# A change to a kernel

A Trainium2 kernel in raw Bass. Each change is traced through the code before it is run; then its result is given, and at the end why.

## The inputs

From the reference program:

~~~python
kernel_name = 'mk_decoder_preln_d1_seqx_r8_05e152'
~~~

The reference program's inputs, by name, type and shape:

~~~text
x: float32 [32, 128, 128]
ctx_1024: float32 [32, 128, 128]
L0_attn_w_qkv: float32 [384, 128]
L0_attn_w_out: float32 [128, 128]
L0_xattn_Wq: float32 [128, 128]
L0_xattn_bq: float32 [128]
L0_xattn_Wk: float32 [128, 128]
L0_xattn_bk: float32 [128]
L0_xattn_Wv: float32 [128, 128]
L0_xattn_bv: float32 [128]
L0_xattn_Wo: float32 [128, 128]
L0_xattn_bo: float32 [128]
L0_ffn_gate_w: float32 [128, 8]
L0_ffn_w1: float32 [8, 128, 512]
L0_ffn_w2: float32 [8, 512, 128]
~~~

## The kernel

This version passes the check below. Parts that the changes do not touch are left out, as marked.

~~~python
import math
from itertools import zip_longest
import numpy as np
import concourse.bass as bass
from concourse import mybir
P = 128
B = 32
HEADS, HD = 16, 8
BLK = 32
NBLK = P // BLK
# ... lines 11 to 18 stand in the diff
MASKED = -1e30
E, F, TOPK = 8, 512, 2
FC = F // P
TOKENS = B * P
CAP = TOKENS + P
ROW = P + 4
BLOCKS = (TOKENS * TOPK + E * (P - 1)) // P
# ... lines 26 to 41 stand in the diff
    c[:, C_IDENT:C_IDENT + P] = np.eye(P)
    inv = (1.0 / np.float32(10000.0) ** (np.arange(0, HD, 2, dtype=np.float32) / np.float32(HD))).astype(np.float32)
    ang = (np.arange(P, dtype=np.float32)[:, None] * inv[None, :]).astype(np.float32)
    cos, sin = np.cos(ang).astype(np.float32), np.sin(ang).astype(np.float32)
# ... lines 46 to 69 stand in the diff
        c[p, C_REGION:C_REGION + E] = np.arange(E) * CAP
    return c
def build(nc, x_in, ctxT_in, consts_in, wself_in, wcross_in, cols_in, rows_in, gate_in, w1_in, w2_in, out):
    from contextlib import ExitStack
    F32, BF16, I32, U32 = mybir.dt.float32, mybir.dt.bfloat16, mybir.dt.int32, mybir.dt.uint32
    ALU, ACT, AX = mybir.AluOpType, mybir.ActivationFunctionType, mybir.AxisListType
    ctx = ExitStack()
    with ctx:
        def sb(name, shape, dt=F32):
            return ctx.enter_context(nc.sbuf_tensor(name, shape, dt))
        def pb(name):
            return ctx.enter_context(nc.psum_tensor(name, [P, 512], F32))
        def sem(name):
            return ctx.enter_context(nc.semaphore(name))
# ... lines 84 to 89 left out
        cols = sb("cols", [P, 2])
        rows = sb("rows", [P, 2 * P])
        gate = sb("gate", [P, E])
        w1 = sb("w1", [P, E * F])
# ... lines 94 to 100 stand in the diff
        mean_var = sb("mean_var", [P, 2, 2])
        eps = sb("eps", [P, 1])
# ... lines 103 to 106 left out
        xnT = sb("xnT", [P, 2, P])
        ctxT = sb("ctxT", [P, 2, P])
# ... lines 109 to 129 stand in the diff
        logits = sb("logits", [P, 2, E])
        top = sb("top", [P, 2, 8])
        top_at = sb("top_at", [P, 2, 8], U32)
        top_atf = sb("top_atf", [P, 2, TOPK])
# ... lines 134 to 148 left out
        skip = sb("skip", [P, E])
        past = sb("past", [P, 2, E])
# ... lines 151 to 158 stand in the diff
        gotT = sb("gotT", [P, 2, P])
# ... lines 160 to 166 stand in the diff
        s_consts, s_wself, s_w = sem("constants_loaded"), sem("self_weights_loaded"), sem("weights_loaded")
        s_moe_w = sem("expert_weights_loaded")
        s_const = sem("constants_made")
        s_zero = sem("buffers_cleared")
        s_ctx = [sem(f"ctx_loaded{i}") for i in range(2)]
        s_stats, s_mv, s_ve, s_rstd = sem("stats_made"), sem("mean_var_made"), sem("var_eps_made"), sem("rstd_made")
        s_xn, s_xTraw, s_xT = sem("xn_made"), sem("xT_in_psum"), sem("xT_made")
        s_bo = sem("bo_added")
# ... lines 175 to 182 stand in the diff
        s_aTraw, s_aT, s_proj, s_res = sem("attT_in_psum"), sem("attT_made"), sem("proj_in_psum"), sem("x_updated")
        s_st3, s_xn3, s_x3Traw, s_x3T = sem("stats3_made"), sem("xn3_made"), sem("x3T_in_psum"), sem("x3T_made")
        s_rows, s_gate, s_ratio = sem("rows_filled"), sem("gate_in_psum"), sem("ratio_made")
        s_choose, s_onehot, s_placed = sem("choosing_steps"), sem("onehot_made"), sem("places_in_psum")
        s_place, s_slot, s_begun = sem("placing_steps"), sem("slots_made"), sem("begin_moved")
# ... lines 188 to 196 left out
        s_sum, s_sum_pool, s_out = sem("results_added"), sem("results_added_by_pool"), sem("out_written")
        block = ctx.enter_context(nc.Block())
        def cv(at, n):
            return consts[:, at:at + n]
# ... lines 201 to 214 stand in the diff
        LAST = (B, B + 5)
        def emit(*steps_at_once):
# ... lines 217 to 233 left out
        def runs(h, c, lead):
            return not isinstance(h, int) or 0 <= c + lead < B
        def wait(eng, s, value):
            if not isinstance(value, int) or value > 0:
                eng.wait_ge(s, value)
        def plain(eng):
            eng.sem_inc(s_plain, 1)
# ... lines 241 to 256 left out
        def _(sp):
# ... lines 258 to 281 left out
            for t in range(B // CH):
                if t in POOL_CHUNKS:
                    sp.wait_ge(s_sum_pool, TOPK * (POOL_CHUNKS.index(t) + 1))
                else:
                    sp.wait_ge(s_sum, TOPK * (DVE_CHUNKS.index(t) + 1))
                sp.dma_start(ov[:, t * CH:(t + 1) * CH, :], xs[:, t * CH:(t + 1) * CH, :]).then_inc(s_out, 16)
            sp.wait_ge(s_out, 16 * (B // CH))
# ... lines 289 to 518 stand in the diff
                if not own and runs(h, c, 4):
                    nc.gpsimd.wait_ge(s_xn, count(4) + 1)
                    nc.gpsimd.tensor_tensor(x_of(TURN * h + (c + 4)), x_of(TURN * h + (c + 4)), rows[:, P:2 * P], ALU.add).then_inc(s_bo, 1)
                yield
# ... lines 523 to 536 left out
            def add_result(h, c):
                if runs(h, c, -1):
                    n = TURN * h + (c - 1 + base)
                    nc.vector.wait_ge(s_proj, n + 1)
                    if not own:
                        nc.vector.wait_ge(s_bo, n - base + 1)
                    nc.vector.tensor_tensor(x_of(TURN * h + (c - 1)), x_of(TURN * h + (c - 1)), p_proj, ALU.add).then_inc(s_res, 1)
            def normalise(h, c):
                norm_now, norm3_now = runs(h, c, 4), not own and runs(h, c, -2)
                if norm_now or norm3_now:
                    n = TURN * h + (c + 4 + base)
                    nc.vector.wait_ge(s_rstd, n + 1)
                    nc.vector.wait_ge(s_mv, n + 1)
                    if norm_now:
                        wait(nc.vector, s_xTraw, n - 1)
                        nc.vector.tensor_scalar(xn[:, c % 2, :], x_of(TURN * h + (c + 4)), mean_var[:, 0, 0:1], rstd[:, 0:1],
                                                    ALU.subtract, ALU.mult).then_inc(s_xn, 1)
                    if norm3_now:
                        wait(nc.vector, s_rows, TURN * h + (c - 5))
                        nc.vector.tensor_scalar(xn3[:, (c - 2) % 4, :], x_of(TURN * h + (c - 2)), mean_var[:, 1, 0:1], rstd[:, 1:2],
                                                    ALU.subtract, ALU.mult).then_inc(s_xn3, 1)
            def turn_qk(h, c):
                if not runs(h, c, 2):
                    return
# ... lines 561 to 570 stand in the diff
                def at(lead):
# ... lines 572 to 620 stand in the diff
                    wait(nc.vector, s_rstd, n)
                    if runs(h, c, 5):
                        if own and isinstance(h, int) and c == -1:
# ... lines 624 to 630 left out
                    if runs(h, c, 5):
                        nc.vector.wait_ge(s_stats, n + 1)
                        plain(nc.vector)
                        a = nc.vector.bn_aggr(mean_var[:, 0, :], stats[:, 0, :])
                    if not own and runs(h, c, -1):
                        nc.vector.wait_ge(s_st3, at(-1) + 1)
# ... lines 637 to 645 stand in the diff
        def choosing(h, c):
            if c % 2 == 0 and runs(h, c, -4):
                return True, TURN // 2 * h + (c - 4) // 2
            return False, None
        def placing(h, c):
            if c % 2 == 1 and runs(h, c, -5):
                return True, TURN // 2 * h + (c - 5) // 2
            return False, None
        def route_pe(h, c):
# ... lines 655 to 660 stand in the diff
                    wait(nc.tensor, s_choose, CHOOSE_STEPS * (TURN // 2 * h + (c - 5) // 2) + 1)
                t = (c - 3) % 2
                nc.tensor.matmul(p_logits[:, t * E:(t + 1) * E], x3T[:, :], gate[:, :], start=True, stop=True).then_inc(s_gate, 1)
            now, pair = placing(h, c)
            if now:
                nc.tensor.wait_ge(s_onehot, pair + 1)
                mm = nc.tensor.matmul(p_place, before_bf[:, :], onehot[:, :, :].rearrange("p g e -> p (g e)"), start=True, stop=False,
                                      skip_group_check=True)
                for g in range(2 * TOPK):
                    mm = nc.tensor.matmul(p_place[:, (g + 1) * E:], ones_bf[:, :],
# ... lines 671 to 680 left out
        def route_act(h, c):
            if runs(h, c, -2):
                n = TURN * h + (c - 2)
                nc.scalar.wait_ge(s_x3Traw, n + 1)
                wait(nc.scalar, s_gate, n)
                nc.scalar.copy(x3T[:, :], p_x3T).then_inc(s_x3T, 1)
# ... lines 687 to 856 left out
        def read_rows(h, c, lead, first=None):
# ... lines 858 to 909 left out
        def expert_pool(h, c, _):
            n = U * h + c
            if block_there(h, c, -1):
                slot = (c - 1) % U
                nc.gpsimd.wait_ge(s_y, n)
                plain(nc.gpsimd)
                nc.gpsimd.indirect_dma_start(out=results, out_offset=bass.IndirectOffsetOnAxis(ap=result_at[:, slot:slot + 1], axis=0),
                                             in_=weighted[:, slot, :], in_offset=None,
                                             bounds_check=TOPK * TOKENS - 1, oob_is_err=False).then_inc(s_back[slot], 16)
        kinds = [attention(0), attention(1)]
        @block.tensor
        def _(pe):
# ... lines 922 to 928 stand in the diff
            expert_steps(pe, expert_pe)
# ... lines 930 to 938 stand in the diff
            send_pads(act, range(E // 2, E))
            act.wait_ge(s_tab, 1)
            expert_steps(act, expert_act)
        @block.gpsimd
        def _(pool):
# ... lines 944 to 950 stand in the diff
        @block.vector
        def _(dve):
            nc.vector.memset(eps[:, :], EPS).then_inc(s_const, 1)
# ... lines 954 to 971 stand in the diff
            for t in range(2):
                for k in range(TOPK):
                    nc.vector.tensor_scalar(result_no[:, t, k:k + 1], rowno, float(k * TOKENS + t * P), None, ALU.add).then_inc(s_const, 1)
# ... lines 975 to 986 left out
    qkv, wo = f(i["L0_attn_w_qkv"]), f(i["L0_attn_w_out"])
    half = np.arange(P).reshape(HEADS, 2, HD // 2)[:, ::-1].reshape(-1)
    q, k, v = qkv[0:P], qkv[P:2 * P], qkv[2 * P:]
    order = np.concatenate([np.arange(b * BLK, (b + 1) * BLK) for b in BLOCK_ORDER])
# ... lines 991 to 1013 left out
~~~

## The check

Each version is built for the chip and then run in the instruction-level simulator with its race detector on. The run must end, and the outputs must be finite and agree with the reference within bounds. A version can fail by a data race, a semaphore race, a deadlock, NaN or inf, wrong values, a read of memory that it has not written, or a refusal by the build. The simulator fills memory that was never written with NaN and refuses most reads of bytes that still belong to an earlier tile.

## Change 1, to the kernel above

~~~diff
--- before.py
+++ after.py
@@ -11,8 +11,10 @@
 G = 4
 NG = HEADS // G
 WIN = 2 * BLK
-PAIRS = HEADS // 2
-VC = 2 * HD + 2
+CHUNKS = 2 * NG
+VD = HD + 1
+VROW = G * VD
+HALF = NG // 2
 SELF_WINDOW, CROSS_WINDOW = 32, 16
 SCALE = 1.0 / math.sqrt(HD)
 EPS = 1e-5
@@ -26,16 +28,14 @@
 U = 8
 C_IDENT = 0
 C_COS = C_IDENT + P
-C_SIN = C_COS + 2 * P
-C_MASKS = C_SIN + 2 * P
-C_HEAD = C_MASKS + 2 * WIN
-C_GROUP = C_HEAD + G
-C_BEFORE = C_GROUP + NG
+C_SIN = C_COS + P
+C_MASKS = C_SIN + P
+C_HEAD = C_MASKS + 4 * WIN
+C_BEFORE = C_HEAD + G
 C_IOTA = C_BEFORE + P
 C_ROWNO = C_IOTA + E
 C_REGION = C_ROWNO + 1
 C_END = C_REGION + E
-KEYS_OF = [(0, None), (0, 1), (2, 1), (2, 3)]
 BLOCK_ORDER = (0, 2, 1, 3)
 def shape_constants():
     c = np.zeros((P, C_END), np.float32)
@@ -46,24 +46,20 @@
     feat = np.arange(P) % HD
     cosT = cos.T[feat % (HD // 2)]
     sinT = sin.T[feat % (HD // 2)] * np.where(feat < HD // 2, -1.0, 1.0)[:, None]
-    order = np.concatenate([np.arange(b * BLK, (b + 1) * BLK) for b in BLOCK_ORDER])
-    c[:, C_COS:C_COS + P], c[:, C_COS + P:C_COS + 2 * P] = cosT, cosT[:, order]
-    c[:, C_SIN:C_SIN + P], c[:, C_SIN + P:C_SIN + 2 * P] = sinT, sinT[:, order]
-    for q in range(P):
-        for slot in range(2):
-            block = KEYS_OF[q // BLK][slot]
-            for k in range(BLK):
-                if block is None:
-                    own, cross = False, k < min(q + 1, CROSS_WINDOW - 1 - q)
+    c[:, C_COS:C_COS + P], c[:, C_SIN:C_SIN + P] = cosT, sinT
+    for first in range(2):
+        for q in range(BLK):
+            for k in range(WIN):
+                key, at = k - BLK, q
+                if first and key < 0:
+                    own, cross = False, k < min(at + 1, CROSS_WINDOW - 1 - at)
                 else:
-                    key = block * BLK + k
-                    own = key <= q and q - key < SELF_WINDOW
-                    cross = key <= q and q - key < CROSS_WINDOW and key - (q - CROSS_WINDOW + 1) <= q
+                    own = key <= at and at - key < SELF_WINDOW
+                    cross = key <= at and at - key < CROSS_WINDOW and (not first or key - (at - CROSS_WINDOW + 1) <= at)
                 for n, allowed in enumerate((own, cross)):
-                    c[q, C_MASKS + n * WIN + slot * BLK + k] = 0.0 if allowed else MASKED
+                    c[q::BLK, C_MASKS + (2 * n + first) * WIN + k] = 0.0 if allowed else MASKED
     for p in range(P):
         c[p, C_HEAD + (p // HD) % G] = 1.0
-        c[p, C_GROUP + p // (G * HD)] = 1.0
         c[p, C_BEFORE + p + 1:C_BEFORE + P] = 1.0
         c[p, C_IOTA:C_IOTA + E] = np.arange(E)
         c[p, C_ROWNO] = p
@@ -94,7 +90,7 @@
         w2 = sb("w2", [P, E * F])
         ident_bf = sb("ident_bf", [P, P], BF16)
         minus_ident_bf = sb("minus_ident_bf", [P, P], BF16)
-        masks_bf = sb("masks_bf", [P, 2 * WIN], BF16)
+        masks_bf = sb("masks_bf", [P, 2, 2, WIN], BF16)
         ones_bf = sb("ones_bf", [P, P], BF16)
         before_bf = sb("before_bf", [P, P], BF16)
         stats = sb("stats", [P, 2, 6])
@@ -109,21 +105,22 @@
         turned_cos = sb("turned_cos", [P, 2, P])
         turned_sin = sb("turned_sin", [P, 2, P])
         qk = sb("qk", [P, 2, P])
-        q_groups = sb("q_groups", [P, NG, P])
-        k_heads = sb("k_heads", [P, G, P + BLK])
+        k_heads = sb("k_heads", [P, G, BLK + P])
         shift = sb("shift", [P, HEADS], BF16)
-        peak = sb("peak", [P, HEADS])
-        lowered = sb("lowered", [P, HEADS, WIN])
-        probs = sb("probs", [P, HEADS * WIN])
-        probsT = sb("probsT", [P, PAIRS, P])
-        values = sb("values", [P, 4, NBLK, PAIRS, VC])
-        inv_sum = sb("inv_sum", [P, PAIRS, 2])
+        probs = sb("probs", [P, 2, 2, HEADS // 2, BLK])
+        probsT = sb("probsT", [P, CHUNKS, P])
+        values = sb("values", [P, 4, NBLK + 1, NG, G, VD])
+        inv_sum = sb("inv_sum", [P, HEADS, 1])
+        bvcol = sb("bvcol", [P, 1])
+        bv_out = sb("bv_out", [P, P])
         att = sb("att", [P, P])
         attT = sb("attT", [P, P])
-        p_scores = [pb("p_scores0"), pb("p_scores1")]
-        p_probsT = [pb("p_probsT0"), pb("p_probsT1")]
-        p_qk, p_v, p_att, p_misc = pb("p_qk"), pb("p_v"), pb("p_att"), pb("p_misc")
-        p_xT, p_attT, p_proj = p_misc[:, 0:P], p_misc[:, P:2 * P], p_misc[:, 2 * P:3 * P]
+        p_scores = ctx.enter_context(nc.psum_tensor("p_scores", [P, HEADS, P], F32))
+        p_probsT, p_qk, p_v_bank, p_att_bank = pb("p_probsT"), pb("p_qk"), pb("p_v_bank"), pb("p_att_bank")
+        p_v, p_xT, p_x3T, p_bvo = [p_v_bank[:, i * P:(i + 1) * P] for i in range(4)]
+        p_att, p_attT, p_proj = p_att_bank[:, 0:NG * VROW], p_att_bank[:, 160:160 + P], p_att_bank[:, 288:288 + P]
+        p_logits, p_place = p_att_bank[:, 416:416 + 2 * E], p_att_bank[:, 432:432 + (2 * TOPK + 1) * E]
+        p_total = p_place[:, 2 * TOPK * E:]
         row = sb("row", [P, 4, TOPK, ROW])
         xn3 = sb("xn3", [P, 4, P])
         x3T = sb("x3T", [P, P])
@@ -151,8 +148,7 @@
         block_sum = sb("block_sum", [P, 2])
         block_f = sb("block_f", [P, 2])
         block_tab = sb("block_tab", [P, 2, BLOCKS], I32)
-        p_x3T, p_block = p_qk[:, 3 * P:4 * P], p_probsT[0][:, 0:2 * P]
-        p_logits, p_place, p_total = p_att[:, 160:160 + 2 * E], p_att[:, 192:192 + (2 * TOPK + 1) * E], p_att[:, 192 + 2 * TOPK * E:192 + (2 * TOPK + 1) * E]
+        p_block = p_probsT[:, 0:2 * P]
         got = sb("got", [P, U, ROW])
         w1_now = sb("w1_now", [P, 2, F])
         w2_now = sb("w2_now", [P, 2, F])
@@ -160,7 +156,9 @@
         hidden = sb("hidden", [P, 2, F])
         weighted = sb("weighted", [P, U, P])
         result_at = sb("result_at", [P, U], U32)
-        p_gotT, p_hidden, p_y = [p_misc[:, 0:P], p_qk[:, 0:P]], p_scores, [p_att[:, 0:P], p_v[:, 0:P]]
+        p_hidden = [p_scores[:, i * G:(i + 1) * G, :].rearrange("p g k -> p (g k)") for i in range(2)]
+        p_gotT = [p_scores[:, i * G, :] for i in range(2, 4)]
+        p_y = [p_att_bank[:, 0:P], p_v]
         CH = 4
         back = sb("back", [P, B // CH, TOPK, CH, P])
         s_x = [sem(f"x_loaded{i}") for i in range(2)]
@@ -175,8 +173,7 @@
         s_qkraw, s_rot, s_qk = sem("qk_in_psum"), sem("rotary_parts"), sem("qk_made")
         s_spread = sem("qk_spread")
         s_scores, s_max, s_shifted = sem("scores_made"), sem("max_made"), sem("scores_shifted")
-        s_masked = sem("scores_masked_by_dve")
-        s_grouped = sem("q_grouped")
+        s_rows_w, s_bvo, s_bvo_sb, s_bias = sem("bias_rows_loaded"), sem("bv_out_in_psum"), sem("bv_out_made"), sem("out_bias_made")
         s_probs, s_pTraw, s_pT = sem("probs_made"), sem("probsT_in_psum"), sem("probsT_made")
         s_vraw, s_v = sem("v_in_psum"), sem("v_made")
         s_attraw, s_inv, s_att = sem("att_in_psum"), sem("sums_inverted"), sem("att_made")
@@ -201,14 +198,10 @@
         def x_of(n):
             return x[:, bass.ts(n, P)]
         ident = cv(C_IDENT, P)
-        def key_step(j):
-            first, second = KEYS_OF[j]
-            at = BLOCK_ORDER.index(first)
-            return at, (NBLK if second is None else BLOCK_ORDER.index(second)) - at
-        def pair_of_blocks(tile, j):
-            at, step = key_step(j)
-            v = tile.rearrange("p h (b k) -> p h b k", k=BLK)
-            return v[:, :, at:at + step + 1:step, :]
+        def natural(tile):
+            return tile.rearrange("p (lo hi k) -> p hi lo k", lo=2, k=BLK)
+        def group_cols(tile, g):
+            return tile.rearrange("p (r g d) -> p r g d", g=G, d=HD)[:, :, g, :]
         FIRST = -5
         TURN = 4
         LOOP_FROM = (2, 8)
@@ -289,230 +282,242 @@
         def attention(kind):
             base = B * kind
             own = kind == 0
-            act_groups = 3 if own else 2
             w = wself if own else wcross
             wq, wqr, wk, wkr, wv, wo = (
                 [w[:, i * P:(i + 1) * P] for i in range(6)] if own
                 else [w[:, 0:P], None, w[:, P:2 * P], None, w[:, 2 * P:3 * P], w[:, 3 * P:4 * P]])
-            def dve_masks(half):
-                return own and half == 1
             def exists(h, c, lead):
                 return not isinstance(h, int) or 0 <= base + c + lead < 2 * B
-            def take_values(eng, h, c):
-                if runs(h, c, 2):
-                    n = TURN * h + (c + 2 + base)
-                    slot = (c + 2) % 4
-                    eng.wait_ge(s_vraw, n + 1)
-                    wait(eng, s_attraw, n - 3)
-                    if n_is_first(n):
-                        eng.wait_ge(s_zero, 3)
-                    for t in range(2):
-                        for key_slot in range(2):
-                            lo = t * WIN + key_slot * BLK
-                            for v in range(2):
-                                js = [j for j in range(NBLK) if KEYS_OF[j][key_slot] == 2 * v + key_slot]
-                                src = p_v[lo:lo + BLK, v * P:(v + 1) * P].rearrange("p (m t d) -> p m t d", t=2, d=HD)[:, :, t, :]
-                                src = src.unsqueeze(1).to_broadcast([BLK, len(js), PAIRS, HD])
-                                dst = values[lo:lo + BLK, slot, js[0]:js[-1] + 1, :, t * HD:(t + 1) * HD]
-                                if own:
-                                    a = nc.scalar.copy(dst, src)
-                                else:
-                                    bv = rows[lo:lo + BLK, 0:P].rearrange("p (m t d) -> p m t d", t=2, d=HD)[:, :, t, :]
-                                    a = nc.vector.tensor_tensor(dst, src, bv.unsqueeze(1).to_broadcast([BLK, len(js), PAIRS, HD]), ALU.add)
-                    a.then_inc(s_v, 1)
-            def project(h, c):
-                if runs(h, c, -1):
-                    n = TURN * h + (c - 1 + base)
-                    nc.tensor.wait_ge(s_aT, n + 1)
-                    nc.tensor.matmul(p_proj, attT[:, :], wo, start=True, stop=True).then_inc(s_proj, 1)
+            def folds_bias(h, c):
+                return not own and isinstance(h, int) and c == FIRST
             def pe_step(h, c):
                 def at(lead):
                     return TURN * h + (c + lead)
                 def count(lead):
                     return TURN * h + (c + lead + base)
+                def v_bank_read():
+                    if isinstance(h, int) and base + c == B + FIRST + 1:
+                        nc.tensor.wait_ge(s_bvo_sb, 1)
+                    if exists(h, c, 1):
+                        wait(nc.tensor, s_v, count(1) + 1)
+                    if exists(h, c, 2):
+                        wait(nc.tensor, s_xT, count(2) + 1)
+                    if not own and runs(h, c, -3):
+                        nc.tensor.wait_ge(s_x3T, at(-3) + 1)
                 if runs(h, c, 1):
                     n = count(1)
-                    for r in range(NG):
-                        half = r // 2
-                        if r % 2 == 0:
-                            if n_of_self(n):
-                                wait(nc.tensor, s_masked if half else s_shifted, n if half else 2 * n - 1)
-                            else:
-                                wait(nc.tensor, s_probs, 2 * n - 1 + half)
-                            if not dve_masks(half):
-                                nc.tensor.matmul(p_scores[half][:, :], ident_bf[:, :],
-                                                 masks_bf[:, kind * WIN:(kind + 1) * WIN].unsqueeze(1).to_broadcast([P, HEADS // 2, WIN]),
+                    for half in range(2):
+                        wait(nc.tensor, s_probs, 2 * n - 1 + half)
+                        plain(nc.tensor)
+                        for r in range(2 * half, 2 * half + 2):
+                            for j in range(NBLK):
+                                nc.tensor.matmul(p_scores[j * BLK:(j + 1) * BLK, r * G:(r + 1) * G, 0:WIN],
+                                                 ident_bf[r * BLK:(r + 1) * BLK, r * BLK:(r + 1) * BLK],
+                                                 masks_bf[r * BLK:(r + 1) * BLK, kind, int(j == 0), :].unsqueeze(1).to_broadcast([BLK, G, WIN]),
                                                  start=True, stop=False, skip_group_check=True)
-                        if r == 0:
-                            nc.tensor.wait_ge(s_spread, n + 1)
-                            nc.tensor.wait_ge(s_grouped, n + 1)
-                        for j in range(NBLK):
-                            out_ = p_scores[r // 2][j * BLK:(j + 1) * BLK, (r % 2) * G * WIN:(r % 2 + 1) * G * WIN]
-                            mm = nc.tensor.matmul(out_, q_groups[:, r, j * BLK:(j + 1) * BLK],
-                                                  pair_of_blocks(k_heads[:, :, :], j),
-                                                  start=dve_masks(r // 2), stop=dve_masks(r // 2) or r % 2 == 1, skip_group_check=True)
-                        if r % 2 == 1:
-                            mm.then_inc(s_scores, 1)
+                    nc.tensor.wait_ge(s_spread, n + 1)
+                    plain(nc.tensor)
+                    for half in range(2):
+                        for r in range(2 * half, 2 * half + 2):
+                            for j in range(NBLK):
+                                mm = nc.tensor.matmul(p_scores[j * BLK:(j + 1) * BLK, r * G:(r + 1) * G, 0:WIN],
+                                                      qk[r * BLK:(r + 1) * BLK, 0, j * BLK:(j + 1) * BLK],
+                                                      k_heads[r * BLK:(r + 1) * BLK, :, j * BLK:j * BLK + WIN],
+                                                      start=False, stop=False, skip_group_check=True)
+                        mm.then_inc(s_scores, 1)
+                yield
+                if runs(h, c, 2):
+                    n = count(2)
+                    nc.tensor.wait_ge(s_xT, n + 1)
+                    wait(nc.tensor, s_qk, n)
+                    tokens = xnT[:, (c + 2) % 2, :]
+                    if own:
+                        nc.tensor.matmul(p_qk[:, 0:P], wq, tokens, start=True, stop=True)
+                        nc.tensor.matmul(p_qk[:, P:2 * P], wk, tokens, start=True, stop=True)
+                        nc.tensor.matmul(p_qk[:, 2 * P:3 * P], wqr, tokens, start=True, stop=True)
+                        nc.tensor.matmul(p_qk[:, 3 * P:4 * P], wkr, tokens, start=True, stop=True).then_inc(s_qkraw, 1)
+                    else:
+                        slot = (c + 2) % 2
+                        nc.tensor.matmul(p_qk[:, 0:P], wq, tokens, start=True, stop=True)
+                        nc.tensor.wait_ge(s_ctx[slot], 8 * TURN * h + 16 * ((c + 2) // 2 + 1))
+                        nc.tensor.matmul(p_qk[:, P:2 * P], wk, natural(ctxT[:, slot, :]), start=True, stop=True).then_inc(s_qkraw, 1)
                 yield
                 if runs(h, c, -1):
                     n = count(-1)
                     nc.tensor.wait_ge(s_att, n + 1)
                     wait(nc.tensor, s_aT, n)
                     wait(nc.tensor, s_res, n)
-                    if exists(h, c, 2):
-                        nc.tensor.wait_ge(s_xT, count(2) + 1)
                     nc.tensor.transpose(p_attT, att[:, :], ident).then_inc(s_aTraw, 1)
-                yield
-                if runs(h, c, 2):
-                    n = count(2)
-                    nc.tensor.wait_ge(s_xT, n + 1)
-                    wait(nc.tensor, s_qk, n)
-                    if not own and runs(h, c, -3):
-                        nc.tensor.wait_ge(s_x3T, at(-3) + 1)
-                    q_tokens = xnT[:, (c + 2) % 2, :].rearrange("p (lo hi k) -> p hi lo k", lo=2, k=BLK)
-                    if own:
-                        nc.tensor.matmul(p_qk[:, 0:P], wq, q_tokens, start=True, stop=True)
-                        nc.tensor.matmul(p_qk[:, P:2 * P], wk, xnT[:, (c + 2) % 2, :], start=True, stop=True)
-                        nc.tensor.matmul(p_qk[:, 2 * P:3 * P], wqr, q_tokens, start=True, stop=True)
-                        nc.tensor.matmul(p_qk[:, 3 * P:4 * P], wkr, xnT[:, (c + 2) % 2, :], start=True, stop=True).then_inc(s_qkraw, 1)
-                    else:
-                        slot = (c + 2) % 2
-                        nc.tensor.matmul(p_qk[:, 0:P], wq, q_tokens, start=True, stop=True)
-                        nc.tensor.wait_ge(s_ctx[slot], 8 * TURN * h + 16 * ((c + 2) // 2 + 1))
-                        nc.tensor.matmul(p_qk[:, P:2 * P], wk, ctxT[:, slot, :], start=True, stop=True).then_inc(s_qkraw, 1)
-                yield
-                if own:
-                    project(h, c)
-                else:
-                    route_pe(h, c)
                 yield
                 if runs(h, c, 0):
                     n = count(0)
-                    for m in range(PAIRS):
-                        if m % 4 == 0:
-                            nc.tensor.wait_ge(s_probs, 2 * n + 1 + m // 4)
-                            wait(nc.tensor, s_pT, 2 * n - 1 + m // 4)
-                        mm = nc.tensor.transpose(p_probsT[m // 4][:, (m % 4) * P:(m % 4 + 1) * P],
-                                                 probs[:, m * P:(m + 1) * P], ident)
-                        if m % 4 == 3:
-                            mm.then_inc(s_pTraw, 1)
-                if not own:
-                    project(h, c)
-                yield
-                if runs(h, c, 2):
-                    n = count(2)
-                    wait(nc.tensor, s_v, n)
-                    src = xnT[:, (c + 2) % 2, :] if own else ctxT[:, (c + 2) % 2, :]
-                    for v in range(2):
-                        for quarter in range(4):
-                            pos = BLOCK_ORDER.index(2 * v + quarter % 2)
-                            mm = nc.tensor.matmul(p_v[quarter * BLK:(quarter + 1) * BLK, v * P:(v + 1) * P],
-                                                  src[:, pos * BLK:(pos + 1) * BLK], wv, start=True, stop=True)
-                    mm.then_inc(s_vraw, 1)
-                yield
-                if not own and runs(h, c, 1):
+                    nc.tensor.wait_ge(s_probs, 2 * n + 1)
+                    wait(nc.tensor, s_pT, 2 * n)
+                    turn_probs(0).then_inc(s_pTraw, 1)
+                yield
+                if runs(h, c, 1):
                     n = count(1)
                     for half in range(2):
                         nc.tensor.wait_ge(s_max, 2 * n + 1 + half)
-                        mm = nc.tensor.matmul(p_scores[half][:, :], minus_ident_bf[:, :],
-                                              shift[:, half * 8:half * 8 + 8].unsqueeze(2).to_broadcast([P, 8, WIN]),
-                                              start=False, stop=True, skip_group_check=True)
+                        for r in range(2 * half, 2 * half + 2):
+                            mm = nc.tensor.matmul(p_scores[:, r * G:(r + 1) * G, 0:WIN], minus_ident_bf[:, :],
+                                                  shift[:, r * G:(r + 1) * G].unsqueeze(2).to_broadcast([P, G, WIN]),
+                                                  start=False, stop=True, skip_group_check=True)
                         mm.then_inc(s_shifted, 1)
                 yield
+                if runs(h, c, -1):
+                    nc.tensor.wait_ge(s_aT, count(-1) + 1)
+                if not own:
+                    route_pe(h, c)
+                if runs(h, c, -1):
+                    nc.tensor.matmul(p_proj, attT[:, :], wo, start=True, stop=True).then_inc(s_proj, 1)
+                yield
+                if runs(h, c, 0):
+                    n = count(0)
+                    nc.tensor.wait_ge(s_probs, 2 * n + 2)
+                    nc.tensor.wait_ge(s_pT, 2 * n + 1)
+                    turn_probs(1).then_inc(s_pTraw, 1)
+                yield
+                if runs(h, c, 2):
+                    v_bank_read()
+                    src = xnT[:, (c + 2) % 2, :] if own else ctxT[:, (c + 2) % 2, :]
+                    for b in range(NBLK):
+                        pos = b if own else BLOCK_ORDER.index(b)
+                        for g in range(G):
+                            mm = nc.tensor.matmul(p_v[g * BLK:(g + 1) * BLK, b * BLK:(b + 1) * BLK],
+                                                  src[:, pos * BLK:(pos + 1) * BLK], group_cols(wv, g), start=True, stop=True)
+                    mm.then_inc(s_vraw, 1)
+                if not own and runs(h, c, -2):
+                    n = at(-2)
+                    v_bank_read()
+                    nc.tensor.wait_ge(s_xn3, n + 1)
+                    nc.tensor.transpose(p_x3T, xn3[:, (c - 2) % 4, :], ident).then_inc(s_x3Traw, 1)
                 if runs(h, c, 3):
                     n = count(3)
+                    v_bank_read()
                     nc.tensor.wait_ge(s_xn, n + 1)
-                    wait(nc.tensor, s_xT, n)
-                    wait(nc.tensor, s_res, count(0) if exists(h, c, -1) else 0)
                     nc.tensor.transpose(p_xT, xn[:, (c + 3) % 2, :], ident).then_inc(s_xTraw, 1)
-                yield
-                if not own and runs(h, c, -2):
-                    n = at(-2)
-                    nc.tensor.wait_ge(s_xn3, n + 1)
-                    wait(nc.tensor, s_x3T, n)
-                    if runs(h, c, 2):
-                        nc.tensor.wait_ge(s_qk, count(2) + 1)
-                    nc.tensor.transpose(p_x3T, xn3[:, (c - 2) % 4, :], ident).then_inc(s_x3Traw, 1)
+                if folds_bias(h, c):
+                    v_bank_read()
+                    nc.tensor.matmul(p_bvo, bvcol[:, 0:1].to_broadcast([P, P]), wo, start=True, stop=True).then_inc(s_bvo, 1)
                 yield
                 if runs(h, c, 0):
                     n = count(0)
                     slot = c % 4
                     nc.tensor.wait_ge(s_v, n + 1)
                     wait(nc.tensor, s_att, n)
+                    wait(nc.tensor, s_res, n)
                     if not own:
                         route_bank(nc.tensor, h, c)
-                    for m in range(PAIRS):
-                        if m % 4 == 0:
-                            nc.tensor.wait_ge(s_pT, 2 * n + 1 + m // 4)
-                        for j in range(NBLK):
-                            mm = nc.tensor.matmul(p_att[j * BLK:(j + 1) * BLK, m * VC:(m + 1) * VC],
-                                                  probsT[:, m, j * BLK:(j + 1) * BLK], values[:, slot, j, m, :],
-                                                  start=True, stop=True)
+                    for r in range(NG):
+                        if r % HALF == 0:
+                            nc.tensor.wait_ge(s_pT, 2 * n + 1 + r // HALF)
+                        for ks in range(2):
+                            for j in range(NBLK):
+                                mm = nc.tensor.matmul(p_att[j * BLK:(j + 1) * BLK, r * VROW:(r + 1) * VROW],
+                                                      probsT[:, 4 * (r // HALF) + 2 * ks + r % HALF, j * BLK:(j + 1) * BLK],
+                                                      values[:, slot, j + ks, r, :, :],
+                                                      start=(ks == 0), stop=(ks == 1), skip_group_check=True)
                     mm.then_inc(s_attraw, 1)
+            def turn_probs(half):
+                for i in range(CHUNKS // 2):
+                    ks, r = i // 2, i % 2
+                    mm = nc.tensor.transpose(p_probsT[:, i * P:(i + 1) * P],
+                                             probs[:, half, ks, r * G:(r + 1) * G, :].rearrange("p g k -> p (g k)"), ident)
+                return mm
             def act_step(h, c):
+                def at(lead):
+                    return TURN * h + (c + lead)
                 def count(lead):
                     return TURN * h + (c + lead + base)
+                def v_bank_written():
+                    if isinstance(h, int) and base + c == B + FIRST:
+                        nc.scalar.wait_ge(s_bvo, 1)
+                    if exists(h, c, 2):
+                        wait(nc.scalar, s_vraw, count(2) + 1)
+                    if exists(h, c, 3):
+                        wait(nc.scalar, s_xTraw, count(3) + 1)
+                    if not own and runs(h, c, -2):
+                        nc.scalar.wait_ge(s_x3Traw, at(-2) + 1)
+                def copy_probsT(half):
+                    n = count(0)
+                    nc.scalar.wait_ge(s_pTraw, 2 * n + 1 + half)
+                    nc.scalar.copy(probsT[:, 4 * half:4 * half + 4, :],
+                                   p_probsT[:, :].rearrange("p (m q) -> p m q", q=P)).then_inc(s_pT, 1)
+                def exponent(half):
+                    n = count(1)
+                    nc.scalar.wait_ge(s_shifted, 2 * n + 1 + half)
+                    wait(nc.scalar, s_pTraw, 2 * n - 1 + half)
+                    nc.scalar.activation(probs[:, half, :, :, :].rearrange("p s h k -> p h s k"),
+                                         p_scores[:, half * 8:half * 8 + 8, 0:WIN].rearrange("p h (s k) -> p h s k", s=2),
+                                         ACT.Exp, scale=SCALE).then_inc(s_probs, 1)
+                if not own and runs(h, c, 2):
+                    n = count(2)
+                    nc.scalar.wait_ge(s_qkraw, n + 1)
+                    wait(nc.scalar, s_spread, n)
+                    wait(nc.scalar, s_scores, 2 * n)
+                    nc.scalar.activation(qk[:, 1, :], p_qk[:, P:2 * P], ACT.Identity, bias=cols[:, 1:2])
+                    nc.scalar.activation(qk[:, 0, :], p_qk[:, 0:P], ACT.Identity, bias=cols[:, 0:1]).then_inc(s_qk, 1)
+                yield
                 if runs(h, c, -1):
                     n = count(-1)
                     nc.scalar.wait_ge(s_aTraw, n + 1)
                     wait(nc.scalar, s_proj, n)
                     nc.scalar.copy(attT[:, :], p_attT).then_inc(s_aT, 1)
                 yield
-                if not own and runs(h, c, 2):
-                    n = count(2)
-                    nc.scalar.wait_ge(s_qkraw, n + 1)
-                    wait(nc.scalar, s_spread, n)
-                    nc.scalar.activation(qk[:, 1, :], p_qk[:, P:2 * P], ACT.Identity, bias=cols[:, 1:2])
-                    nc.scalar.activation(qk[:, 0, :], p_qk[:, 0:P], ACT.Identity, bias=cols[:, 0:1]).then_inc(s_qk, 1)
-                yield
                 if runs(h, c, 0):
-                    n = count(0)
-                    wait(nc.scalar, s_attraw, n)
-                    for half in range(2):
-                        nc.scalar.wait_ge(s_pTraw, 2 * n + 1 + half)
-                        nc.scalar.copy(probsT[:, 4 * half:4 * half + 4, :],
-                                       p_probsT[half][:, :].rearrange("p (m q) -> p m q", q=P)).then_inc(s_pT, 1)
+                    wait(nc.scalar, s_attraw, count(0))
+                    copy_probsT(0)
+                yield
+                if runs(h, c, 1):
+                    exponent(0)
+                yield
+                if runs(h, c, 0):
+                    copy_probsT(1)
+                yield
+                if runs(h, c, 1):
+                    exponent(1)
+                yield
+                if runs(h, c, 3):
+                    n = count(3)
+                    v_bank_written()
+                    wait(nc.scalar, s_vraw, n - 1)
+                    nc.scalar.copy(xnT[:, (c + 3) % 2, :], p_xT).then_inc(s_xT, 1)
+                if not own and runs(h, c, -2):
+                    v_bank_written()
+                    wait(nc.scalar, s_gate, at(-2))
+                    nc.scalar.copy(x3T[:, :], p_x3T).then_inc(s_x3T, 1)
                 if runs(h, c, 2):
                     n = count(2)
-                    nc.scalar.wait_ge(s_qk, n + 1)
-                    wait(nc.scalar, s_scores, 2 * n)
-                    for r in range(act_groups):
-                        a = nc.scalar.activation(q_groups[:, r, :], qk[:, 0, :], ACT.Identity, scale=cv(C_GROUP + r, 1))
-                    a.then_inc(s_grouped, 1)
-                yield
-                if runs(h, c, 1):
-                    n = count(1)
-                    for half in range(2):
-                        nc.scalar.wait_ge(s_shifted, 2 * n + 1 + half)
-                        wait(nc.scalar, s_pTraw, 2 * n - 1 + half)
-                        nc.scalar.activation(probs[:, half * 512:half * 512 + 512],
-                                             lowered[:, half * 8:half * 8 + 8, :].rearrange("p h k -> p (h k)") if own else p_scores[half][:, :],
-                                             ACT.Exp, scale=SCALE).then_inc(s_probs, 1)
-                yield
-                if runs(h, c, 3):
-                    n = count(3)
-                    nc.scalar.wait_ge(s_xTraw, n + 1)
-                    wait(nc.scalar, s_vraw, n - 1)
-                    nc.scalar.copy(xnT[:, (c + 3) % 2, :].rearrange("p (lo hi k) -> p lo hi k", lo=2, k=BLK),
-                                   p_xT.rearrange("p (hi lo k) -> p lo hi k", lo=2, k=BLK)).then_inc(s_xT, 1)
-                if own:
-                    take_values(nc.scalar, h, c)
-                else:
+                    slot = (c + 2) % 4
+                    v_bank_written()
+                    wait(nc.scalar, s_attraw, n - 3)
+                    if n_is_first(n):
+                        nc.scalar.wait_ge(s_zero, 6)
+                    for g in range(G):
+                        lo = g * BLK
+                        a = nc.scalar.copy(values[lo:lo + BLK, slot, 1:, :, g, 0:HD],
+                                           p_v[lo:lo + BLK, :].rearrange("p (b r d) -> p b r d", b=NBLK, d=HD))
+                    a.then_inc(s_v, 1)
+                if folds_bias(h, c):
+                    v_bank_written()
+                    nc.scalar.copy(bv_out[:, :], p_bvo).then_inc(s_bvo_sb, 1)
+                if not own:
                     fill_rows(h, c)
-                    route_act(h, c)
                     ratio_act(h, c)
             def pool_step(h, c):
                 def count(lead):
                     return TURN * h + (c + lead + base)
+                if folds_bias(h, c):
+                    nc.gpsimd.wait_ge(s_bvo_sb, 1)
+                    nc.gpsimd.tensor_tensor(rows[:, P:2 * P], rows[:, P:2 * P], bv_out[:, :], ALU.add).then_inc(s_bias, 1)
+                    nc.gpsimd.wait_ge(s_bias, 1)
                 if runs(h, c, 2):
                     n = count(2)
                     nc.gpsimd.wait_ge(s_qk, n + 1)
                     wait(nc.gpsimd, s_scores, 2 * n)
-                    nc.gpsimd.tensor_tensor(k_heads[:, :, 0:P], qk[:, 1:2, :].to_broadcast([P, G, P]),
-                                            cv(C_HEAD, G).unsqueeze(2).to_broadcast([P, G, P]), ALU.mult)
-                    nc.gpsimd.tensor_tensor(q_groups[:, act_groups:, :], qk[:, 0:1, :].to_broadcast([P, NG - act_groups, P]),
-                                            cv(C_GROUP + act_groups, NG - act_groups).unsqueeze(2).to_broadcast([P, NG - act_groups, P]),
-                                            ALU.mult).then_inc(s_spread, 1)
+                    nc.gpsimd.tensor_tensor(k_heads[:, :, BLK:], qk[:, 1:2, :].to_broadcast([P, G, P]),
+                                            cv(C_HEAD, G).unsqueeze(2).to_broadcast([P, G, P]), ALU.mult).then_inc(s_spread, 1)
                 if not own and (not isinstance(h, int) or c <= B):
                     route_pool(h, c, [c - 6])
                 yield
@@ -561,10 +566,10 @@
                 n = TURN * h + (c + 2 + base)
                 nc.vector.wait_ge(s_qkraw, n + 1)
                 wait(nc.vector, s_spread, n)
-                wait(nc.vector, s_grouped, n)
+                wait(nc.vector, s_scores, 2 * n)
                 pq = p_qk[:, :].rearrange("p (t f k) -> p t f k", t=2, f=2)
-                nc.vector.tensor_tensor(turned_cos[:, :, :], pq[:, 0], cv(C_COS, 2 * P).rearrange("p (f k) -> p f k", f=2), ALU.mult)
-                nc.vector.tensor_tensor(turned_sin[:, :, :], pq[:, 1], cv(C_SIN, 2 * P).rearrange("p (f k) -> p f k", f=2), ALU.mult).then_inc(s_rot, 1)
+                nc.vector.tensor_tensor(turned_cos[:, :, :], pq[:, 0], cv(C_COS, P).unsqueeze(1).to_broadcast([P, 2, P]), ALU.mult)
+                nc.vector.tensor_tensor(turned_sin[:, :, :], pq[:, 1], cv(C_SIN, P).unsqueeze(1).to_broadcast([P, 2, P]), ALU.mult).then_inc(s_rot, 1)
                 nc.vector.wait_ge(s_rot, n + 1)
                 nc.vector.tensor_tensor(qk[:, :, :], turned_cos[:, :, :], turned_sin[:, :, :], ALU.add).then_inc(s_qk, 1)
             def dve_step(h, c):
@@ -572,49 +577,20 @@
                     return TURN * h + (c + lead)
                 def count(lead):
                     return TURN * h + (c + lead + base)
-                if own and not runs(h, c, 1):
-                    normalise(h, c)
-                    turn_qk(h, c)
-                    add_result(h, c)
                 if runs(h, c, 1):
                     n = count(1)
                     for half in range(2):
-                        if own and half == 1:
-                            normalise(h, c)
-                            turn_qk(h, c)
-                            add_result(h, c)
                         nc.vector.wait_ge(s_scores, 2 * n + 1 + half)
                         wait(nc.vector, s_shifted, 2 * n - 1 + half)
-                        scores = p_scores[half][:, :].rearrange("p (h k) -> p h k", k=WIN)
-                        if dve_masks(half):
-                            wait(nc.vector, s_probs, 2 * n - 1 + half)
-                            nc.vector.tensor_tensor(lowered[:, half * 8:half * 8 + 8, :], scores,
-                                                    cv(C_MASKS + kind * WIN, WIN).unsqueeze(1).to_broadcast([P, 8, WIN]), ALU.add).then_inc(s_masked, 1)
-                            nc.vector.wait_ge(s_masked, n + 1)
-                            scores = lowered[:, half * 8:half * 8 + 8, :]
-                        nc.vector.tensor_reduce((peak if own else shift)[:, half * 8:half * 8 + 8], scores, AX.X, ALU.max).then_inc(s_max, 1)
-                        if own:
-                            nc.vector.wait_ge(s_max, 2 * n + 1 + half)
-                            wait(nc.vector, s_probs, 2 * n - 1 + half)
-                            nc.vector.tensor_tensor(lowered[:, half * 8:half * 8 + 8, :], scores,
-                                                    peak[:, half * 8:half * 8 + 8].unsqueeze(2).to_broadcast([P, 8, WIN]), ALU.subtract).then_inc(s_shifted, 1)
+                        nc.vector.tensor_reduce(shift[:, half * 8:half * 8 + 8], p_scores[:, half * 8:half * 8 + 8, 0:WIN],
+                                                AX.X, ALU.max).then_inc(s_max, 1)
+                if own:
+                    turn_qk(h, c)
+                add_result(h, c)
+                normalise(h, c)
                 if not own:
-                    normalise(h, c)
-                    add_result(h, c)
                     route_dve_bank(h, c)
-                    take_values(nc.vector, h, c)
                     route_dve(h, c)
-                yield
-                if runs(h, c, 0):
-                    n = count(0)
-                    nc.vector.wait_ge(s_attraw, n + 1)
-                    pairs = p_att[:, 0:PAIRS * VC].rearrange("p (m v) -> p m v", v=VC)
-                    nc.vector.reciprocal(inv_sum[:, :, :], pairs[:, :, 2 * HD:VC]).then_inc(s_inv, 1)
-                    nc.vector.wait_ge(s_inv, n + 1)
-                    wait(nc.vector, s_aTraw, n)
-                    nc.vector.tensor_tensor(att[:, :].rearrange("p (m t d) -> p m t d", t=2, d=HD),
-                                            pairs[:, :, 0:2 * HD].rearrange("p m (t d) -> p m t d", t=2),
-                                            inv_sum[:, :, :].unsqueeze(3).to_broadcast([P, PAIRS, 2, HD]), ALU.mult).then_inc(s_att, 1)
                 yield
                 if runs(h, c, 5) or (not own and runs(h, c, -1)):
                     n = count(5)
@@ -637,9 +613,17 @@
                         plain(nc.vector)
                         a = nc.vector.bn_aggr(mean_var[:, 1, :], stats[:, 1, :])
                     a.then_inc(s_mv, 1)
+                yield
+                if runs(h, c, 0):
+                    n = count(0)
+                    nc.vector.wait_ge(s_attraw, n + 1)
+                    heads = p_att.rearrange("p (h v) -> p h v", v=VD)
+                    nc.vector.reciprocal(inv_sum[:, :, :], heads[:, :, HD:VD]).then_inc(s_inv, 1)
+                    nc.vector.wait_ge(s_inv, n + 1)
+                    wait(nc.vector, s_aTraw, n)
+                    nc.vector.tensor_tensor(att[:, :].rearrange("p (h d) -> p h d", d=HD), heads[:, :, 0:HD],
+                                            inv_sum[:, :, :].to_broadcast([P, HEADS, HD]), ALU.mult).then_inc(s_att, 1)
             return pe_step, act_step, pool_step, dve_step
-        def n_of_self(n):
-            return (n.max_val if not isinstance(n, int) else n) <= B
         def n_is_first(n):
             return isinstance(n, int) and n == 0
         CHOOSE_STEPS, PLACE_STEPS = 6, 8
@@ -655,6 +639,8 @@
             n = TURN * h + (c - 3)
             if runs(h, c, -3):
                 nc.tensor.wait_ge(s_x3T, n + 1)
+                if isinstance(h, int) and c > B:
+                    nc.tensor.wait_ge(s_res, 2 * B)
                 if c % 2 == 0:
                     wait(nc.tensor, s_begun, TURN // 2 * h + (c - 4) // 2)
                 else:
@@ -922,7 +908,7 @@
             pe.wait_ge(s_consts, 16)
             pe.wait_ge(s_wself, 16)
             pe.wait_ge(s_const, 8)
-            pe.wait_ge(s_zero, 4)
+            pe.wait_ge(s_zero, 10)
             attend(pe, kinds[0][0], kinds[1][0])
             pe.wait_ge(s_slot, B // 2)
             table_pe()
@@ -930,9 +916,10 @@
         @block.scalar
         def _(act):
             act.dma_start(consts[:, :], consts_in).then_inc(s_consts, 16)
+            act.dma_start(rows[:, :], rows_in.partition_broadcast(P)).then_inc(s_rows_w, 16)
             act.dma_start(wcross[:, :], wcross_in).then_inc(s_w, 16)
             act.dma_start(cols[:, :], cols_in).then_inc(s_w, 16)
-            act.dma_start(rows[:, :], rows_in.partition_broadcast(P)).then_inc(s_w, 16)
+            act.dma_start(bvcol[:, :], rows_in[0:P].rearrange("(p o) -> p o", o=1)).then_inc(s_w, 16)
             act.dma_start(gate[:, :], gate_in).then_inc(s_w, 16)
             attend(act, kinds[0][1], kinds[1][1])
             nc.scalar.activation(hidden[0:1, 0, 0:1], eps[0:1, 0:1], ACT.Gelu)
@@ -944,7 +931,14 @@
             nc.gpsimd.memset(k_heads[:, :, :], 0.0).then_inc(s_zero, 1)
             pool.wait_ge(s_consts, 16)
             pool.wait_ge(s_const, 8)
-            pool.wait_ge(s_zero, 4)
+            pool.wait_ge(s_zero, 6)
+            pool.wait_ge(s_rows_w, 16)
+            for g in range(G):
+                lo = g * BLK
+                nc.gpsimd.tensor_scalar(values[lo:lo + BLK, :, 0, :, g, 0:HD],
+                                        group_cols(rows[lo:lo + BLK, 0:P], g).unsqueeze(1).to_broadcast([BLK, 4, NG, HD]),
+                                        -1.0, None, ALU.mult).then_inc(s_zero, 1)
+            pool.wait_ge(s_zero, 10)
             attend(pool, kinds[0][2], kinds[1][2])
             expert_steps(pool, expert_pool)
             add_results(pool, nc.gpsimd, POOL_CHUNKS, s_sum_pool)
@@ -954,18 +948,18 @@
             nc.vector.memset(minus_half[:, :], -0.5).then_inc(s_const, 1)
             nc.vector.memset(ones_bf[:, :], 1.0).then_inc(s_const, 1)
             nc.vector.memset(onehot[:, 2 * TOPK:, :], 0.0).then_inc(s_const, 1)
-            nc.vector.memset(values[:, :, :, :, :], 0.0).then_inc(s_zero, 1)
+            nc.vector.memset(values[:, :, :, :, :, :], 0.0).then_inc(s_zero, 1)
             dve.wait_ge(s_zero, 2)
-            every = values[:, :, :, :, :].rearrange("p s j m v -> p (s j m) v")
-            nc.vector.memset(every[0:WIN, :, 2 * HD:2 * HD + 1], 1.0).then_inc(s_zero, 1)
-            nc.vector.memset(every[WIN:P, :, 2 * HD + 1:VC], 1.0).then_inc(s_zero, 1)
+            every = values[:, :, :, :, :, :].rearrange("p s b r g v -> p (s b r) g v")
+            for g in range(G):
+                nc.vector.memset(every[g * BLK:(g + 1) * BLK, :, g, HD:VD], 1.0).then_inc(s_zero, 1)
             nc.vector.memset(mean_var[:, :, :], 1.0)
             nc.vector.memset(row[:, :, :, P + 2:ROW], 0.0)
             nc.vector.memset(pad_row[:, :], 0.0).then_inc(s_pads, 1)
             dve.wait_ge(s_consts, 16)
             nc.vector.tensor_copy(ident_bf[:, :], ident).then_inc(s_const, 1)
             nc.vector.tensor_scalar(minus_ident_bf[:, :], ident, -1.0, None, ALU.mult).then_inc(s_const, 1)
-            nc.vector.tensor_copy(masks_bf[:, :], cv(C_MASKS, 2 * WIN)).then_inc(s_const, 1)
+            nc.vector.tensor_copy(masks_bf[:, :, :, :].rearrange("p n f k -> p (n f k)"), cv(C_MASKS, 4 * WIN)).then_inc(s_const, 1)
             nc.vector.tensor_copy(before_bf[:, :], cv(C_BEFORE, P)).then_inc(s_const, 1)
             nc.vector.tensor_copy(begin[:, :], cv(C_REGION, E)).then_inc(s_const, 1)
             rowno = consts[:, C_ROWNO:C_ROWNO + 1]
~~~

### Trace

1. Hunks, in order.
- Constants: CHUNKS=8, VD=9, VROW=36, HALF=2. The consts columns are re-laid: C_COS and C_SIN take P each, C_MASKS takes 4*WIN, C_GROUP goes.
- Masks: indexed by (kind, first) and repeated over the four quadrants.
- SBUF: `q_groups`, `peak`, `lowered` go; `values` becomes [P,4,5,4,4,9]; `bvcol`, `bv_out` arrive.
- PSUM: one `p_scores` of [P,16,128], `p_probsT`, `p_qk`, `p_v_bank`, `p_att_bank`; the router and expert views move.
- Semaphores: `s_masked`, `s_grouped` go; `s_rows_w`, `s_bvo`, `s_bvo_sb`, `s_bias` arrive.
- PE, ACT, Pool and DVE steps are rewritten, `route_pe` gains a wait, and the preambles change the `s_zero` counts and `s_w` loads.

2. Space. `p_scores` holds 16*128*4 = 8192 bytes, four banks; the other four tiles take one each, so eight of eight. Four heads fill one 2 KiB bank, so group r is bank r. In `p_att_bank` the ranges are 0:144, 160:288, 288:416, 416:432 and 432:472, all disjoint. SBUF loses 2048+4096 bytes of `q_groups` and `lowered` and gains 2304 in `values` plus about 500, so it shrinks.

3. Do masks and scores land properly? For r=3, j=0: lhsT `ident_bf[96:128, 96:128]`, rhs `masks_bf[96:128, kind, 1, :]`, output partitions 0:32, bank 3. Rows `c[q::BLK, ...]` hold the same mask in each quadrant. Each (bank, quadrant) gets one start=True and then one score matmul with start=False, which adds. The Trainium skill's PSUM page warns against different row tiles writing one bank at once; bank r gets only row tile r here. The K=128 shift matmul to that bank comes after `s_max`, hence after the scores finished.

4. Window content. Score columns for block j are `k_heads[..., j*32:j*32+64]`, keys block j-1 then j, because real keys begin at column BLK and the first 32 stay zero from the memset. The mask uses key=k-32, which matches. For j>0 the dropped clause was key <= 2q-15, always true for q>=32 with key<=q. For j=0 padding keeps `k < min(at+1, 15-at)`. Equivalent.

5. Probabilities and values. `turn_probs(half)` chunk i has ks=i//2, r=i%2, copied to `probsT[4*half+i]`; the reader uses `4*(r//2)+2*ks+r%2`. For r=3, ks=1 both give 7. Partitions are (g,k), and `values[g*32.., slot, 1:, :, g, 0:8]` receives `p_v` columns (b r d), made from `group_cols(wv, g)`, head 4r+g. Index j+ks picks block j-1 or j. Output column r*36+g*9+v is h*9+v, as `heads` reads. Within bank × quadrant j the order is ks=0 start, ks=1 add, then the next r; nothing starts between the two halves of a group.

6. Does the folded bias survive padding? Real values carry no bv; index 0 holds -bv and a 1 for the sum. After normalising, wo times (att + bv) gives padding zero value, as before. Self attention multiplies -bv by exp of -1e30, zero. `p_bvo` is sum over k of bv[k]*wo[k,n] on every row, added to `rows[:, P:2P]` with `s_bias` awaited before the first bo add at c=-4.

7. Token order. `xnT` is now natural; cos and sin are natural; ctx keys go through `natural`, turning stored 0,2,1,3 into 0..3; ctx values use `BLOCK_ORDER.index(b)`. Consistent.

8. `s_zero`: values memset 1, k_heads memset 1, four ones memsets make 6; Pool adds four only after waiting 6, so ACT's wait for 6 cannot be met early. PE waits 10. `s_w` stays at four DMAs of 16. `rows` is used by Pool only, after `s_rows_w`. Where PE waits on `s_w` before `wo` and `bvcol` at cross c=-5 is in left-out lines.

9. V bank, all written by PE and read by ACT. Take global step 29: own V of 31 waits `s_v`>=31, `s_xT`>=32; the cross xT of 32 waits the same. ACT then waits `s_vraw`>=32, `s_xTraw`>=33 before its first read. At step 27 PE writes V 29, xT 30, then bvo; ACT waits `s_bvo`; at 28 PE waits `s_bvo_sb`. At cross c=30, `exists(1)` gives `s_v`>=64, covering the last V. x3T of n waits `s_x3T`>=n. No overlap found.

10. Could Pool's fold block the pipeline? Pool at step 27 waits for ACT's end of step 27. PE and ACT there need spread of 28, from Pool's step 26, and rstd of 30, from its step 25. It releases.

11. Att bank: router outputs now share it with attT and proj. PE attT at step c waits `s_att` count(-1)+1, and on DVE that instruction follows step c-1's router reads in a strict FIFO. Next come `s_aT`, router matmuls, proj. DVE's router work in step c sits after `add_result`, which waits that proj. Att then waits `s_res` n and `route_bank`, whose body is left out. At c=33 there is no attT, and the added `s_res` >= 64 guards the last proj read.

12. Scores cycle. PE masks of n wait `s_probs` 2n-1 and 2n, the exps of n-1. DVE max waits `s_scores` and the previous shift. exp(0) of count(1) waits turn 0 of count(0), earlier on PE than the shift; turn 1 needs copy 0, which ACT does first. DVE's half 1 read uses banks 2,3 while PE shifts banks 0,1. No cycle.

13. `qk` is now read directly by PE. DVE's `turn_qk` and ACT's cross write both wait `s_scores` 2n; PE sees new data through `s_spread`, issued after Pool's `s_qk` wait. At the handover, step 30, ACT needs `s_scores`>=64, `s_qkraw`>=33, both already issued by PE phases 0 and 1. `xnT` reuse is held by `s_vraw`, n-1.

14. Expert views: hidden in banks 0,1, gotT in 2,3, y in att and V banks, `p_block` in `p_probsT`. All are separate, and the table work begins after `s_slot`, when attention readers have finished.

15. Forecast: no fault traced. The riskiest access is PE's attT and proj writes into the bank DVE reads for routing, closed by `nc.tensor.wait_ge(s_att, n + 1)` and `add_result` preceding `route_dve_bank`. Residual risk lies in left-out `route_bank` and the place of the `s_w` wait. A pass is expected.

Verdict before the run: it passes the check (chance of passing: 79 in 100).

### Result

The version deadlocked.

~~~text
DeadlockException: Deadlock detected!
simulate(): machine quiescent with 19 timeline(s) still parked — deadlock:
  Core 0: PE waits for DVE, DVE waits for PE.
  The program has branches, so an instruction said to be still to come may never run.
  Core 0: PE is stuck at I-1802 (Matmult, kernel.py:363): max_made (Sem123) is 64 and must be >= 65. DVE I-8298 (TensorReduce, kernel.py:585) would add 1, but comes 2 instructions after I-8295, where DVE is stuck; 39 more instructions would add to it.
  Core 0: DVE is stuck at I-8295 (TensorTensor, kernel.py:548): proj_in_psum (Sem139) is 30 and must be >= 31. PE I-1808 (Matmult, kernel.py:373) would add 1, but comes 4 instructions after I-1802, where PE is stuck; 21 more 
~~~

## Trying a fix

PE waits for `s_max` 65, the first half of cross tile 32: cross c=-1, while self runs c=31. DVE waits for `s_proj` 31, self tile 30, in `add_result`. The message is cut after that. The two kinds are likely interleaved phase by phase in the left-out `emit`. DVE's phase 0 holds both `tensor_reduce` and `add_result`, so self's `add_result` stands before cross's maximum. Change 1 moved PE's projection to the phase after the shift matmuls, which wait for that maximum; self's projection thus follows cross's shift, closing the cycle. Step c=32 of self repeats it. A repair must issue both kinds' maxima before either `add_result`. A `yield` after the reductions does so and keeps PE's new order, in which the router matmuls precede the projection.

~~~diff
--- before.py
+++ after.py
@@ -585,4 +585,5 @@
                         nc.vector.tensor_reduce(shift[:, half * 8:half * 8 + 8], p_scores[:, half * 8:half * 8 + 8, 0:WIN],
                                                 AX.X, ALU.max).then_inc(s_max, 1)
+                yield
                 if own:
                     turn_qk(h, c)
~~~

At self c=31 and 32, DVE now reduces cross tiles 32 and 33 first. Their scores are PE's phase 0, so PE passes the shift and issues projections 30 and 31, which release `add_result`. No other step changes its DVE order, since the kinds overlap with a cross maximum only there. No count or space changes. The risk is what the deadlock hid: the routing in the shared attention bank, the expert views, and the left-out `emit` and `route_bank`. Chance of passing: 82 in 100.

The patched version passed the check.

The run confirms that both tiles of the handover now get through and that no later fault shows in the simulator; the patched version was not run on a chip. The patch cures the fault and keeps all of change 1, with no wait added. The interleaving in the left-out `emit` was a guess, marked "likely"; the message itself gives the two orders that matter, the projection after the shift on PE and the reduction after the stuck `add_result` on DVE. That a repair must issue the maxima before either `add_result` was too strict: issuing self's projection before cross's shift on PE is another place to mend, not tried.

## Why change 1 failed

A blocked wait holds everything later on its queue, so two in-order queues must not each wait for an instruction behind the other's stuck one. The rule comes from the code and the message; the Trainium skill's PSUM and TensorE pages agree (VectorE strict FIFO, matmuls in program order), so a chip would hang too; not run.

The kernel before change 1 had the same DVE order at the handover, but its PE issued the self `project(h, c)` in phase 3, before the cross shift in phase 6.

The trace in hindsight. Step 12 went wrong. It closed with "No cycle" after following one kind's waits, where DVE's reduction for count(1) stands before `add_result` in the same phase. It assumed that order also holds while two kinds run. Steps 9, 10 and 13 had already laid the kinds side by side at steps 27 to 30, but none took step 31, the first where self attention has no reduction left while cross attention has its first.

Printed code pointed to it: `attend(pe, kinds[0][0], kinds[1][0])`, `def emit(*steps_at_once)` with `zip_longest` imported, and the `yield` positions on PE and DVE.

Step 11 relied on `add_result` waiting for the projection as a protection and did not ask what that wait blocks. Step 15 therefore named the wrong place as riskiest.

To carry over. When a change moves work between the `yield` phases of two interleaved pipelines, write out each engine's order at the handover step, where one pipeline's guarded blocks drop out, and check that no wait stands ahead of the other pipeline's increment in a cycle.
